# Gate weights carried in the gathered token rows of the MoE stage: wider `xn_rows`, a ten-slot `xg` ring, and the separate gate gather removed

A Trainium2 kernel in raw Bass, reviewed for correctness before it was run.

## The reference

~~~python
import numpy as np
import jax
import jax.numpy as jnp
def _softmax(x, axis=-1):
    return jax.nn.softmax(x, axis=axis)
def _gelu(x):
    return jax.nn.gelu(x, approximate=True)
def _silu(x):
    return jax.nn.silu(x)
def _sigmoid(x):
    return jax.nn.sigmoid(x)
def _layernorm(x, axis=-1, eps=1e-05):
    m = jnp.mean(x, axis=axis, keepdims=True)
    v = jnp.var(x, axis=axis, keepdims=True)
    return (x - m) / jnp.sqrt(v + eps)
def _scatter_add(tgt, idx, src, axis=0):
    return tgt.at[idx].add(src)
def _segment_sum(src, seg, n):
    return jax.ops.segment_sum(src, seg, n)
kernel_name = 'mk_xattn_ffn_d1_seqx_r4_7cc1a6'
def setup_inputs(seed: int=0):
    np.random.seed(seed)
    _w = jnp.asarray
    def _rec_inputs():
        import jax
        import jax.numpy as jnp
        _rk = jax.random.key(seed)
        x = 7.22e-05 + 1 * jax.random.normal(jax.random.fold_in(_rk, 1), (4, 1024, 256), jnp.float32)
        _lenS = 1024 - jax.random.randint(jax.random.fold_in(_rk, 7), (4,), 0, max(1, 1024 // 4) + 1, jnp.int32)
        _lenS2 = 77 - jax.random.randint(jax.random.fold_in(_rk, 8), (4,), 0, max(1, 77 // 4) + 1, jnp.int32)
        _ctx_1024P = jax.random.normal(jax.random.fold_in(_rk, 11), (4, 16, 256), jnp.float32)
        _ctx_1024c = jax.random.dirichlet(jax.random.fold_in(_rk, 511), 0.3 * jnp.ones((16,), jnp.float32), (4, 77))
        _ctx_1024t = jnp.einsum('bsk,bkd->bsd', _ctx_1024c, _ctx_1024P)
        _ctx_1024t = _ctx_1024t * jax.lax.rsqrt(jnp.mean(jnp.square(_ctx_1024t)) + 1e-12) * 0.953939
        ctx_1024 = 4.13588e-05 + 0.999923 * (_ctx_1024t + 0.3 * jax.random.normal(jax.random.fold_in(_rk, 611), (4, 77, 256), jnp.float32))
        return (x, ctx_1024)
    x, ctx_1024 = _rec_inputs()
    def _L0_xattn_setup():
        import jax, jax.numpy as jnp
        import numpy as np
        INPUTQ_DIM = 256
        EMBED_DIM = 256
        NUM_HEADS = 16
        HEAD_DIM = EMBED_DIM // NUM_HEADS
        def _xavier(key, shape):
            fan_out, fan_in = shape
            limit = float(np.sqrt(6.0 / (fan_in + fan_out)))
            return jax.random.uniform(key, shape, jnp.float32, -limit, limit)
        key = jax.random.key(seed)
        ks = jax.random.split(key, 5)
        B, Nq, N = (4, 512, 512)
        return {'input_q': jax.random.normal(ks[0], (B, Nq, INPUTQ_DIM), jnp.float32), 'input_kv': jax.random.normal(ks[1], (B, N, EMBED_DIM), jnp.float32), 'w_q': _xavier(ks[2], (EMBED_DIM, INPUTQ_DIM)), 'b_q': jnp.zeros((EMBED_DIM,), jnp.float32), 'w_kv': _xavier(ks[3], (2 * EMBED_DIM, EMBED_DIM)), 'b_kv': jnp.zeros((2 * EMBED_DIM,), jnp.float32), 'w_out': _xavier(ks[4], (INPUTQ_DIM, EMBED_DIM)), 'b_out': jnp.zeros((INPUTQ_DIM,), jnp.float32)}
    _L0_xattn_all = _L0_xattn_setup()
    _L0_xattn_in = {k: v for k, v in _L0_xattn_all.items() if k in ('w_q', 'b_q', 'w_kv', 'b_kv', 'w_out', 'b_out')}
    del _L0_xattn_all
    def _L0_ffn_setup():
        import jax, jax.numpy as jnp
        import numpy as np
        TOP_K = 2
        CAP_FACTOR = 1.25
        EPS = 1.1920929e-07
        key = jax.random.key(seed)
        ks = jax.random.split(key, 6)
        B, S, D, E, H = (8, 512, 256, 8, 1024)
        return {'hidden_states': jax.random.normal(ks[0], (B, S, D), jnp.float32), 'wg': jax.random.normal(ks[1], (D, E), jnp.float32) * 0.02, 'fc1_w': jax.random.normal(ks[2], (E, H, D), jnp.float32) * 0.02, 'fc1_b': jnp.zeros((E, H), jnp.float32), 'fc2_w': jax.random.normal(ks[3], (E, H, D), jnp.float32) * 0.02, 'fc2_b': jnp.zeros((E, D), jnp.float32), 'ln_gamma': jnp.ones((D,), jnp.float32), 'ln_beta': jnp.zeros((D,), jnp.float32)}
    _L0_ffn_all = _L0_ffn_setup()
    _L0_ffn_in = {k: v for k, v in _L0_ffn_all.items() if k in ('wg', 'fc1_w', 'fc1_b', 'fc2_w', 'fc2_b', 'ln_gamma', 'ln_beta')}
    del _L0_ffn_all
    return {'x': x, 'ctx_1024': ctx_1024, 'L0_xattn_w_q': _L0_xattn_in['w_q'], 'L0_xattn_b_q': _L0_xattn_in['b_q'], 'L0_xattn_w_kv': _L0_xattn_in['w_kv'], 'L0_xattn_b_kv': _L0_xattn_in['b_kv'], 'L0_xattn_w_out': _L0_xattn_in['w_out'], 'L0_xattn_b_out': _L0_xattn_in['b_out'], 'L0_ffn_wg': _L0_ffn_in['wg'], 'L0_ffn_fc1_w': _L0_ffn_in['fc1_w'], 'L0_ffn_fc1_b': _L0_ffn_in['fc1_b'], 'L0_ffn_fc2_w': _L0_ffn_in['fc2_w'], 'L0_ffn_fc2_b': _L0_ffn_in['fc2_b'], 'L0_ffn_ln_gamma': _L0_ffn_in['ln_gamma'], 'L0_ffn_ln_beta': _L0_ffn_in['ln_beta']}
def reference(x, ctx_1024, L0_xattn_w_q, L0_xattn_b_q, L0_xattn_w_kv, L0_xattn_b_kv, L0_xattn_w_out, L0_xattn_b_out, L0_ffn_wg, L0_ffn_fc1_w, L0_ffn_fc1_b, L0_ffn_fc2_w, L0_ffn_fc2_b, L0_ffn_ln_gamma, L0_ffn_ln_beta):
    import jax
    import jax.numpy as jnp
    def _L0_xattn_ref(input_q, input_kv, w_q, b_q, w_kv, b_kv, w_out, b_out):
        import jax, jax.numpy as jnp
        import numpy as np
        INPUTQ_DIM = 256
        EMBED_DIM = 256
        NUM_HEADS = 16
        HEAD_DIM = EMBED_DIM // NUM_HEADS
        def _xavier(key, shape):
            fan_out, fan_in = shape
            limit = float(np.sqrt(6.0 / (fan_in + fan_out)))
            return jax.random.uniform(key, shape, jnp.float32, -limit, limit)
        B, N, _ = input_kv.shape
        _, Nq, _ = input_q.shape
        H, Dh = (NUM_HEADS, HEAD_DIM)
        q = (input_q @ w_q.T + b_q).reshape(B, Nq, H, Dh).transpose(0, 2, 1, 3)
        kv = (input_kv @ w_kv.T + b_kv).reshape(B, N, H, 2 * Dh).transpose(0, 2, 1, 3)
        k, v = (kv[..., :Dh], kv[..., Dh:])
        scores = jnp.einsum('bhqd,bhkd->bhqk', q, k) / jnp.sqrt(jnp.float32(Dh))
        attn = jax.nn.softmax(scores, axis=-1)
        values = jnp.einsum('bhqk,bhkd->bhqd', attn, v)
        values = values.transpose(0, 2, 1, 3).reshape(B, Nq, EMBED_DIM)
        out = values @ w_out.T + b_out
        return out
    def _L0_ffn_ref(hidden_states, wg, fc1_w, fc1_b, fc2_w, fc2_b, ln_gamma, ln_beta):
        import jax, jax.numpy as jnp
        import numpy as np
        TOP_K = 2
        CAP_FACTOR = 1.25
        EPS = 1.1920929e-07
        B, S, D = hidden_states.shape
        E = wg.shape[1]
        N = B * S
        k = TOP_K
        C = k * int(CAP_FACTOR * ((N + E - 1) // E))
        x = hidden_states.reshape(N, D)
        scores = jax.nn.softmax(x @ wg, axis=-1)
        gates, idx = jax.lax.top_k(scores, k)
        gates = gates / jnp.clip(jnp.sum(gates, -1, keepdims=True), EPS)
        masks = jax.nn.one_hot(idx, E, dtype=jnp.int32)
        counts = masks.sum(0)
        offsets = jnp.concatenate([jnp.zeros((1, E), jnp.int32), jnp.cumsum(counts, 0)[:-1]], 0)
        loc = jnp.cumsum(masks, 0) - 1 + offsets[None]
        loc_sel = (loc * masks).sum(-1)
        keep = loc_sel < C
        gates = gates * keep.astype(gates.dtype)
        pos = jnp.where(keep, idx * C + loc_sel, E * C)
        xk = jnp.broadcast_to(x[:, None, :], (N, k, D)).reshape(N * k, D)
        buf = jnp.zeros((E * C + 1, D), x.dtype).at[pos.reshape(-1)].set(xk)
        disp = buf[:E * C].reshape(E, C, D)
        h = jax.nn.silu(jnp.einsum('ecd,ehd->ech', disp, fc1_w) + fc1_b[:, None, :])
        y = jnp.einsum('ech,ehd->ecd', h, fc2_w) + fc2_b[:, None, :]
        ybuf = jnp.concatenate([y.reshape(E * C, D), jnp.zeros((1, D), y.dtype)], 0)
        combined = jnp.sum(gates[..., None] * ybuf[pos], axis=1)
        res = hidden_states + combined.reshape(B, S, D)
        mu = jnp.mean(res, -1, keepdims=True)
        var = jnp.var(res, -1, keepdims=True)
        return (res - mu) * jax.lax.rsqrt(var + 1e-05) * ln_gamma + ln_beta
    x = x + _L0_xattn_ref(_layernorm(x, axis=-1), ctx_1024, L0_xattn_w_q, L0_xattn_b_q, L0_xattn_w_kv, L0_xattn_b_kv, L0_xattn_w_out, L0_xattn_b_out)
    x = x + _L0_ffn_ref(_layernorm(x, axis=-1), L0_ffn_wg, L0_ffn_fc1_w, L0_ffn_fc1_b, L0_ffn_fc2_w, L0_ffn_fc2_b, L0_ffn_ln_gamma, L0_ffn_ln_beta)
    return x
_drawn_inputs = setup_inputs
def setup_inputs(seed=0):
    import zlib
    import numpy as np
    out = dict(_drawn_inputs(seed))
    spreads = {'L0_xattn_b_q': (0.0, 0.541),
     'L0_xattn_b_kv': (0.0, 0.1),
     'L0_xattn_b_out': (0.0, 0.1),
     'L0_ffn_fc1_b': (0.0, 0.696),
     'L0_ffn_fc2_b': (0.0, 0.1),
     'L0_ffn_ln_gamma': (1.0, 0.2),
     'L0_ffn_ln_beta': (0.0, 0.1)}
    factors = {}
    for name, (base, spread) in spreads.items():
        noise = np.random.default_rng([zlib.crc32(name.encode()), seed]).standard_normal(out[name].shape)
        drawn = base * np.exp(spread * noise) if base else spread * noise
        out[name] = jnp.asarray(drawn.astype(out[name].dtype))
    for name, factor in factors.items():
        out[name] = (out[name] * factor).astype(out[name].dtype)
    return out
~~~

## The kernel before

This version passed the check below.

Parts that the change does not touch are left out, as marked.

~~~python
import concourse.bass as bass
from concourse import mybir
from contextlib import ExitStack
def xattn_moe_kernel(nc, x, ctxT, wqT, bq, wkT, bk, wvT, bv, woT, bo, wg, w1T, b1T, w2, b2, gamma, beta, out):
    f32, f32r, bf16, i32 = mybir.dt.float32, mybir.dt.float32r, mybir.dt.bfloat16, mybir.dt.int32
    ALU, ACT, AX = mybir.AluOpType, mybir.ActivationFunctionType, mybir.AxisListType.X
    ds = bass.ds
    P = 128
    N, D = x.shape
    NT = N // P
    DC = D // P
    _, NB, NK = ctxT.shape
    TPB = NT // NB
    NH, DH = 16, 16
    HH = NH // 2
    KC = HH // 2 * NK
    KH = HH * NK
    NJ = 5
    JW = 124
    JS = JW - 1
    VW = P + HH
    assert JS * (NJ - 1) + JW == KH
    NE, _, HID = w1T.shape
    HJ = HID // P
    CAP = 2 * int(1.25 * ((N + NE - 1) // NE))
    NS = NE * CAP // P
    NST = NS // 2
    SPE = CAP // (2 * P)
    NR = 2
    NC = NR * NT
    EPS_LN, EPS_GATE = 1e-5, 1.1920929e-07
    SCALE = float(DH) ** -0.5
    PAIRS = NT // 2
    xn_rows = nc.dram_tensor("xn_rows", [N, D], f32, kind="Internal").ap()
    sum_rows = nc.dram_tensor("sum_rows", [N + 4 * P, D], f32, kind="Internal").ap()
    gate_rows = nc.dram_tensor("gate_rows", [P * NC, 1], f32, kind="Internal").ap()
    x_t = x.rearrange("(t p) d -> p t d", p=P)
    xn_t = xn_rows.rearrange("(t p) d -> p t d", p=P)
    out_t = out.rearrange("(t p) d -> p t d", p=P)
    sum_t = sum_rows[0:N, :].rearrange("(t p) d -> p t d", p=P)
    def wait(engine, sem, value):
        if not isinstance(value, int) or value > 0:
            engine.wait_ge(sem, value)
    def in_register(engine, value):
        return value if isinstance(value, int) else engine.snap(value)
    def within(t, n):
        return not isinstance(t, int) or 0 <= t < n
    def row(ap):
        return ap.rearrange("(a n) -> a n", a=1).to_broadcast([P, ap.shape[0]])
    sems = {}
    root, only_attn, only_moe = ExitStack(), ExitStack(), ExitStack()
    with root:
        def sb(name, shape, dt=f32, where=root):
            return where.enter_context(nc.sbuf_tensor(name, shape, dt))
        X = sb("X", [P, NT, D])
        w1raw = sb("w1raw", [P, DC, HID])
        w2raw = sb("w2raw", [P, HJ, D])
        ident = sb("ident", [P, P])
        logits = sb("logits", [P, NT, NE])
        gates = sb("gates", [P, NR, NT])
        tokens_e = sb("tokens_e", [P, NE], i32)
        slot_ids = sb("slot_ids", [P, NST, 3, 2], i32)
        b1_sb = sb("b1_sb", [P, NE * HJ])
        b1_now = sb("b1_now", [P, 2, HJ])
        silu_warm = sb("silu_warm", [P, 1])
        minus_half = sb("minus_half", [P, 4])
        upper = sb("upper", [P, P], bf16)
        gamma_sb, beta_sb = sb("gamma_sb", [P, D]), sb("beta_sb", [P, D])
        ones_bf = sb("ones_bf", [P, P], bf16)
        iota_lo = sb("iota_lo", [P, P], bf16)
        iota_hi = sb("iota_hi", [P, NS], bf16)
        my_row = sb("my_row", [P, 1])
        A = only_attn
        KH_hi = sb("KH_hi", [P, NB * 2 * KH], f32r, A)
        KH_lo = sb("KH_lo", [P, NB * 2 * KH], f32r, A)
        VB = sb("VB", [JW, NB * 2 * NJ * VW], f32, A)
# ... lines 77 to 102 left out
        S = ExitStack()
# ... lines 104 to 128 left out
        CH = 8
# ... lines 130 to 132 left out
        sid = sb("sid", [P, NS], f32, A)
        empty = sb("empty", [P, NS], f32, A)
        above = sb("above", [P, NS], f32, A)
        attn_top = nc.sbuf_bytes_remaining
        A.close()
        M = only_moe
        w1_hi, w1_lo = sb("w1_hi", [P, 2, DC, HID], f32r, M), sb("w1_lo", [P, 2, DC, HID], f32r, M)
        w2_hi, w2_lo = sb("w2_hi", [P, 2, HJ, D], f32r, M), sb("w2_lo", [P, 2, HJ, D], f32r, M)
        b2_sb = sb("b2_sb", [P, NE, D], f32, M)
        xg = sb("xg", [P, SPE, 2, D], f32, M)
        xT_hi, xT_lo = sb("xT_hi", [P, 2, DC, 2 * P], f32r, M), sb("xT_lo", [P, 2, DC, 2 * P], f32r, M)
        hraw = sb("hraw", [P, 4, 2, 2 * P], f32, M)
        h_hi, h_lo = sb("h_hi", [P, 2, HJ, 2 * P], f32r, M), sb("h_lo", [P, 2, HJ, 2 * P], f32r, M)
        y_sb = sb("y_sb", [P, 2, 2, D], f32, M)
        gate_s = sb("gate_s", [P, 2 * SPE, 2], f32, M)
        M.close()
        C = ExitStack()
        GT = 2
        NG = NT // GT
        RING = 4
        res = sb("res", [P, NT, D], f32, C)
        z = sb("z", [P, NT, D], f32, C)
        st_d, mv_d = sb("st_d", [P, RING, GT, 6], f32, C), sb("mv_d", [P, RING, GT, 2], f32, C)
        var_d, rstd_d, nmr_d = (sb(n, [P, RING, GT], f32, C) for n in ("var_d", "rstd_d", "nmr_d"))
        C.close()
        banks = root.enter_context(nc.psum_tensor("banks", [P, 8, 512], f32))
        PT, PV, TR, PJ = 4, 5, 6, 7
        QB, LB = 0, 1
        XT, YB = 4, 5
# ... lines 162 to 173 left out
        ).split():
            sems[name] = root.enter_context(nc.semaphore(name))
        def sem(name):
            return sems[name]
        def dma_sem(name):
            return root.enter_context(nc.semaphore(name))
        load_x = [dma_sem(f"load_x{i}") for i in range(4)]
        load_small, load_wq, load_wkv, load_wo = sem("load_small"), sem("load_wq"), sem("load_wkv"), sem("load_wo")
        load_ctx, load_wg, load_b1, load_b2 = sem("load_ctx"), sem("load_wg"), sem("load_b1"), sem("load_b2")
        load_gb, load_w1, load_w2 = sem("load_gb"), sem("load_w1"), sem("load_w2")
        xn_stored = [dma_sem(f"xn_stored{u}") for u in range(2)]
        gathered = [dma_sem(f"gathered{u}") for u in range(SPE)]
        scattered = [dma_sem(f"scattered{u}") for u in range(2)]
        load_gate = [dma_sem(f"load_gate{u}") for u in range(2)]
        load_res = [dma_sem(f"load_res{u}") for u in range(RING)]
        stored = dma_sem("stored")
        block = root.enter_context(nc.Block())
        def attention_steps(engine, step, spread=None):
            for i in (0, 1, 2):
                for u in (0, 1):
                    step(i, u)
                    if spread is not None and 2 * i + u < NB - 1:
                        spread(2 * i + u + 1)
# ... lines 197 to 224 left out
        ST_ROWS = 2 * P
        FEW_FROM = 3
        EARLY, LATE = slice(0, NT - 4), slice(NT - 4, NT)
        V_BANKS = [(PT, PV, TR, PJ)] * 2 + [(TR, PJ)] * 2
# ... lines 229 to 236 left out
        def _(sp):
# ... lines 238 to 247 left out
            sp.wait_ge(sem("zero_made"), 1)
            sp.dma_start(sum_rows[N:N + 4 * P, :].rearrange("(q p) d -> p q d", p=P),
                         zero_row[:].unsqueeze(1).to_broadcast([P, 4, D])).then_inc(sem("trash_zeroed"), 16)
            sp.dma_start(gamma_sb[:], row(gamma)).then_inc(load_gb, 16)
            sp.dma_start(beta_sb[:], row(beta)).then_inc(load_gb, 16)
            def store_xn(i, u):
                if within(2 * i + u - 3, NT):
                    sp.wait_ge(sem("xn2_made"), 2 * i + u - 2)
                    for rows in (xn_t, sum_t):
                        sp.dma_start(rows[:, ds(2 * i + u - 3, 1), :].rearrange("p a d -> p (a d)"),
                                     xn2[:, 1 - u, :]).then_inc(xn_stored[1 - u], 16)
            attention_steps(sp, store_xn)
            sp.wait_ge(sem("logits_made"), NT)
            sp.dma_start(b2_sb[:], b2.rearrange("(a e) d -> a e d", a=1).to_broadcast([P, NE, D])).then_inc(load_b2, 16)
            with sp.Fori(1, NE) as e:
                sp.wait_ge(sem("w_hi_made"), 4 * e - 2)
                sp.wait_ge(sem("w_lo_made"), 4 * e - 2)
                sp.dma_start(w1raw[:], w1T[ds(e, 1)].rearrange("a (c p) h -> p (a c) h", p=P)).then_inc(load_w1, 16)
                sp.wait_ge(sem("w_hi_made"), 4 * e)
                sp.wait_ge(sem("w_lo_made"), 4 * e)
                sp.dma_start(w2raw[:], w2[ds(e, 1)].rearrange("a (j p) d -> p (a j) d", p=P)).then_inc(load_w2, 16)
            sp.wait_ge(scattered[0], 32 * (NST // 2))
            sp.wait_ge(scattered[1], 32 * (NST // 2))
            for g in range(NG + 8):
                if within(g, NG):
                    c, t = g % RING, slice(g * GT, (g + 1) * GT)
                    wait(sp, load_res[c], 16 * (g // RING))
                    sp.dma_start(res[:, t, :], sum_t[:, t, :]).then_inc(load_res[c], 16)
                if within(g - 8, NG):
# ... lines 277 to 281 left out
        def _(pool):
            g = nc.gpsimd
            g.memset(ident[:], 0.0).then_inc(sem("cleared"), 1)
            g.memset(key_of_row[:], 0.0).then_inc(sem("cleared"), 1)
            g.memset(head_of_feature[:], 1.0).then_inc(sem("cleared"), 1)
# ... lines 287 to 314 left out
            def spread_lo(b):
                for f in range(DC):
                    g.tensor_tensor(KH_lo[:, (b * 2 + f) * KH:(b * 2 + f + 1) * KH].rearrange("p (h k) -> p h k", k=NK),
                                    kT_lo[:, f, b * NK:(b + 1) * NK].unsqueeze(1).to_broadcast([P, HH, NK]),
                                    head_of_feature[:].unsqueeze(2).to_broadcast([P, HH, NK]),
                                    ALU.mult).then_inc(sem("k_lo_made"), 1)
            rstd_first(0)
            pool.wait_ge(sem("kT_split"), 2 * DC)
# ... lines 323 to 345 left out
            def bias(j):
                if within(j, PAIRS):
                    pool.wait_ge(sem("xn1_made"), 2 * j + 2)
                    for v in range(2):
                        xt = X[:, ds(2 * j + v, 1), :].rearrange("p a d -> p (a d)")
                        g.tensor_tensor(xt, xt, bo_sb[:], ALU.add).then_inc(sem("x_biased"), 1)
            pool.wait_ge(load_small, 16 * 4)
            bias(0)
            def centre(out, tile, mean, name):
                rows = X[:, ds(tile, 1), :].rearrange("p a d -> p (a d)")
                g.tensor_tensor(out, rows, mean.to_broadcast([P, D]), ALU.subtract).then_inc(sem(name), 1)
            def scale(out, rstd, name):
                g.tensor_tensor(out, out, rstd.to_broadcast([P, D]), ALU.mult).then_inc(sem(name), 1)
            def step(i, u):
                t = 2 * i + u
# ... lines 361 to 369 left out
                if within(t - 2, NT):
                    pool.wait_ge(sem("var2_made"), t - 1)
                    g.tensor_tensor(rstd2[:, u:u + 1], var2[:, u:u + 1], minus_half[:, 0:1], ALU.pow)\
                        .then_inc(sem("rstd2_made"), 1)
                    wait(pool, sem("xn2T_done"), t - 3)
                    wait(pool, xn_stored[u], 32 * (i - 1))
                    centre(xn2[:, u, :], t - 2, mv2[:, u, 0:1], "xn2_centred")
                    pool.wait_ge(sem("rstd2_made"), t - 1)
                    pool.wait_ge(sem("xn2_centred"), t - 1)
                    scale(xn2[:, u, :], rstd2[:, u:u + 1], "xn2_made")
                if u == 0:
                    bias(i + 1)
                    rstd_first(i + 2)
            attention_steps(pool, step)
            AHEAD = SPE - 1
            def gather(st):
                if within(st, NST):
                    u = st % SPE
                    wait(pool, sem("rows_transposed"), st - SPE + 1)
                    for q in range(2):
                        g.indirect_dma_start(xg[:, u, q, :], None, xn_rows,
                                             bass.IndirectOffsetOnAxis(ap=slot_ids[:, st, 0, q:q + 1], axis=0),
                                             bounds_check=N - 1, oob_is_err=False).then_inc(gathered[u], 16)
            def gather_gates(st):
                if within(st, NST):
                    u, k = st % 2, st % (2 * SPE)
                    wait(pool, load_gate[u], 32 * (st // 2))
                    wait(pool, sem("y_scaled"), st + 1 - 2 * SPE)
                    for q in range(2):
                        g.indirect_dma_start(gate_s[:, k, q:q + 1], None, gate_rows,
                                             bass.IndirectOffsetOnAxis(ap=slot_ids[:, st, 2, q:q + 1], axis=0),
                                             bounds_check=P * NC - 1, oob_is_err=False).then_inc(load_gate[u], 16)
            def scatter(st):
                if within(st, NST):
                    u = st % 2
                    wait(pool, scattered[1 - u], 32 * ((st + 1) // 2))
                    pool.wait_ge(sem("y_scaled"), st + 1)
                    for q in range(2):
                        g.indirect_dma_start(sum_rows, bass.IndirectOffsetOnAxis(ap=slot_ids[:, st, 1, q:q + 1], axis=0),
                                             y_sb[:, u, q, :], None, bounds_check=N + 4 * P - 1, oob_is_err=False,
                                             compute_op=ALU.add).then_inc(scattered[u], 16)
            def split_first_quarter(n):
                pool.wait_ge(load_w1 if n < 2 else load_w2, 16)
# ... lines 413 to 421 left out
            for k in range(NC // CH):
                pool.wait_ge(sem("onehot_made"), 2 * k + 1)
                wait(pool, sem("placed"), CH * (k - 1))
                g.tensor_tensor(oh_id[:, k % 2, :, 1, :], oh_hi[:, k % 2],
                                col_no[:, k * CH:(k + 1) * CH].unsqueeze(2).to_broadcast([P, CH, NS]), ALU.mult)\
                    .then_inc(sem("column_made"), 1)
            pool.wait_ge(sem("ids_made"), 1)
            for u in range(2):
                pool.wait_ge(xn_stored[u], 32 * PAIRS)
            gather(0)
            gather(1)
            pool.wait_ge(load_gb, 32)
            pool.wait_ge(sem("trash_zeroed"), 16)
            pool.wait_ge(sem("gates_stored"), 16)
            pool.wait_ge(sem("ids_made"), 3)
            gather_gates(0)
            for st in range(2, AHEAD):
                gather(st)
            for st in range(NST + 2):
                gather(st + AHEAD)
                gather_gates(st + 1)
                scatter(st - 2)
                if st < NT:
                    g.tensor_tensor(X[:, st, :], X[:, st, :], beta_sb[:], ALU.add).then_inc(sem("beta_added"), 1)
            def combine(j, c):
                s = RING * j + c
                if within(s, NG):
                    pool.wait_ge(sem("var3_made"), s + 1)
                    g.tensor_tensor(rstd_d[:, c, :], var_d[:, c, :], minus_half[:, 0:GT], ALU.pow)\
                        .then_inc(sem("rstd3_made"), 1)
                if within(s - 2, NG):
                    for q in range(GT):
                        pool.wait_ge(sem("z_made"), GT * (s - 2) + q + 1)
                        zt = z[:, ds((s - 2) * GT + q, 1), :].rearrange("p a d -> p (a d)")
                        g.tensor_tensor(zt, zt, gamma_sb[:], ALU.mult).then_inc(sem("z_scaled"), 1)
            combine_steps(pool, combine)
        @block.scalar
        def _(act):
# ... lines 460 to 465 left out
            act.wait_ge(sem("wg_cleared"), 1)
            act.dma_start(wg_sb[:, :, 0:NE], wg.rearrange("(c p) e -> p c e", p=P)).then_inc(load_wg, 16)
            act.wait_ge(load_small, 16 * 4)
            for f in range(DC):
# ... lines 470 to 472 left out
            act.wait_ge(sem("masks_made"), 3)
            a.activation(key_of_row_r[:], key_of_row[:], ACT.Copy).then_inc(sem("key_rows_made"), 1)
            act.wait_ge(load_wq, 16)
            a.activation(wq_hi[:], wq_sb[:], ACT.Copy).then_inc(sem("w_hi_ready"), 1)
            def first_layernorm(j):
                if within(j, PAIRS):
# ... lines 479 to 488 left out
            act.wait_ge(sem("v_made"), NB)
            a.activation(v_hi[:], v_sb[:], ACT.Copy).then_inc(sem("v_hi_made"), 1)
            queries(0)
            act.wait_ge(load_wo, 16)
            a.activation(wo_hi[:], wo_sb[:], ACT.Copy).then_inc(sem("w_hi_ready"), 1)
            def router_exp(part, tiles):
                act.wait_ge(sem("router_shifted"), part + 1)
                a.activation(score[:, tiles, :], score[:, tiles, :], ACT.Exp).then_inc(sem("router_exp"), 1)
            def step(i, u):
# ... lines 498 to 500 left out
                def probs_transposed(n):
                    if within(t - 1, NT):
# ... lines 503 to 505 left out
                        a.activation(probsT[:, j0:j0 + w, :].rearrange("r j q -> r (j q)"),
                                     banks[0:JW, PT, 0:w * P], ACT.Copy).then_inc(sem("pT_made"), 1)
                def exp(f):
                    if within(t, NT):
                        act.wait_ge(sem("shifted"), 2 * t + f + 1)
                        e = probs[:, u, f * KH:(f + 1) * KH]
                        a.activation(e, e, ACT.Exp, scale=SCALE).then_inc(sem("probs_made"), 1)
                probs_transposed(0)
                if within(t - 2, NT):
# ... lines 515 to 530 left out
                if within(t - 3, NT):
# ... lines 532 to 534 left out
                    a.activation(logits[:, ds(t - 3, 1), :].rearrange("p a e -> p (a e)"), banks[:, PJ, 256:256 + NE],
                                 ACT.Copy).then_inc(sem("logits_made"), 1)
            attention_steps(act, step)
            router_exp(1, LATE)
            def rows_of_chunk(k):
                act.wait_ge(sem("onehot_made"), 2 * k + 1)
                wait(act, sem("placed"), CH * (k - 1))
                a.activation(oh_id[:, k % 2, :, 0, :], oh_hi[:, k % 2], ACT.Copy, scale=my_row[:, 0:1])\
                    .then_inc(sem("row_made"), 1)
            def split_quarter(e, par, n):
                wait(act, sem("fc2_done"), SPE * (e - 1))
                wait(act, load_w1 if n < 2 else load_w2, 16 * (e + 1))
                hi, lo, raw = w_parts(par, n)
                a.activation(hi, raw, ACT.Copy).then_inc(sem("w_hi_made"), 1)
            def rows_hi(gq, c):
                if within_st(gq, c):
                    act.wait_ge(sem("rows_transposed"), 10 * gq + c + 1)
                    a.activation(xT_hi[:, c % 2].rearrange("p c t -> p (c t)"), banks[:, XT, :], ACT.Copy)\
                        .then_inc(sem("xT_hi_made"), 1)
            for n in range(4):
                split_quarter(0, 0, n)
            for k in range(NC // CH):
                rows_of_chunk(k)
            a.activation(silu_warm[:], my_row[:], ACT.Silu)
            act.wait_ge(sem("gates_made"), 1)
            act.dma_start(gate_rows.rearrange("(p c) a -> p (c a)", p=P), gates[:].rearrange("p r t -> p (r t)"))\
                .then_inc(sem("gates_stored"), 16)
            act.wait_ge(sem("ids_made"), 3)
            rows_hi(0, 0)
            def scale_results(gq, c):
                if within_st(gq, c):
                    act.wait_ge(load_gate[c % 2], 32 * (5 * gq + c // 2 + 1))
                    act.wait_ge(sem("y_made"), 10 * gq + c + 1)
                    for q in range(2):
                        y = y_sb[:, c % 2, q, :]
                        m = a.activation(y, y, ACT.Copy, scale=gate_s[:, c % (2 * SPE), q:q + 1])
                    m.then_inc(sem("y_scaled"), 1)
            def expert_step(gq, c):
                rows_hi(gq, c + 1)
                if within_st(gq, c):
                    st = 10 * gq + c
                    for j in range(HJ):
                        if j % 2 == 0:
                            wait(act, sem("h_lo_made"), 4 * (st - 1) + j // 2 + 1)
                            act.wait_ge(sem("fc1_done"), 4 * st + j // 2 + 1)
                        a.activation(hraw[:, j // 2, j % 2, :], banks[:, j // 2, (j % 2) * 256:(j % 2 + 1) * 256],
# ... lines 581 to 598 left out
        def _(pe):
# ... lines 600 to 616 left out
            def spread(b, banks_of):
# ... lines 618 to 620 left out
                for j in range(NJ):
                    n = b * NJ + j
                    wait(pe, sem("v_placed"), n + 1 - len(banks_of))
                    o, picked = banks[0:JW, banks_of[n % len(banks_of)], 0:D], rows[:, j * JS:j * JS + JW]
                    t_.matmul(o, picked, v_hi[:, b, :], start=True, stop=False)
                    t_.matmul(o, picked, v_lo[:, b, :], start=False, stop=True).then_inc(sem("v_rows_done"), 1)
            def first_layernorm(j):
                if within(j, PAIRS):
# ... lines 629 to 652 left out
            def step(i, u):
# ... lines 654 to 689 left out
                def weigh_values(n):
                    if within(t - 1, NT):
# ... lines 692 to 694 left out
                        if n == 0:
                            wait(pe, sem("vals_made"), t - 1)
                        pe.wait_ge(sem("pT_made"), 4 * (t - 1) + n + 1)
                        for j in range(j0, j0 + w):
# ... lines 699 to 705 left out
                if within(t - 2, NT):
                    pe.wait_ge(sem("vals_made"), t - 1)
                    wait(pe, sem("xn2T_made"), t - 3)
                    for c in range(DC):
                        m = t_.transpose(banks[:, TR, c * P:(c + 1) * P], vals[:, c * P:(c + 1) * P], ident[:])
# ... lines 711 to 721 left out
                if within(t - 2, NT):
                    pe.wait_ge(sem("valsT_hi_made"), t - 1)
                    pe.wait_ge(sem("valsT_lo_made"), t - 1)
                    wait(pe, sem("logits_made"), t - 3)
                    for c in range(DC):
                        m = mm3(banks[:, PJ, 0:D], valsT_hi[:, c, :], valsT_lo[:, c, :], wo_hi[:, c, :], wo_lo[:, c, :],
# ... lines 728 to 755 left out
            pe.wait_ge(sem("route_consts"), 9)
            pe.wait_ge(sem("sel_made"), 2 * NR)
            flat = sel[:].rearrange("p r t e -> p (r t e)")
            t_.matmul(banks[:, 0, :], ones_bf[:], sel[:].rearrange("p r t e -> p e (r t)"), start=True, stop=True).then_inc(sem("counted"), 1)
            t_.matmul(banks[:, 1, :], upper[:], flat, start=True, stop=True).then_inc(sem("counted"), 1)
            for n in range(NC):
# ... lines 762 to 766 left out
                t_.matmul(banks[:, 2, 0:2 * NS], oh_lo[:, w, c, :], oh_id[:, w, c].rearrange("p a s -> p (a s)"),
                          start=(n == 0), stop=(n == NC - 1)).then_inc(sem("placed"), 1)
            def transpose_rows(gq, c):
                if within_st(gq, c):
                    st = 10 * gq + c
                    u = c % SPE
                    pe.wait_ge(gathered[u], 32 * (2 * gq + c // SPE + 1))
                    wait(pe, sem("xT_hi_made"), st)
                    wait(pe, sem("xT_lo_made"), st)
                    for q in range(2):
                        for k in range(DC):
                            m = t_.transpose(banks[:, XT, k * 256 + q * P:k * 256 + (q + 1) * P],
                                             xg[:, u, q, k * P:(k + 1) * P], ident[:])
                    m.then_inc(sem("rows_transposed"), 1)
            def if_tokens(e, before, products):
                if before < FEW_FROM * ST_ROWS:
                    products(True)
                    return
                with pe.If(pe.value_load(tokens_e[0:1, ds(e, 1)], min_val=0, max_val=NR * N) < before + 1):
                    products(False)
                with pe.Else():
                    products(True)
            def fc1(gq, c):
                st, u, w = 10 * gq + c, c % 2, (c // SPE) % 2
                e = 2 * gq + c // SPE
                def columns(used):
# ... lines 793 to 796 left out
                    for j in range(HJ):
                        if j % 2 == 0:
                            wait(pe, sem("h_made"), HJ * (st - 1) + j + 2)
                        hs, o = slice(j * P, (j + 1) * P), banks[:, j // 2, (j % 2) * 256:(j % 2 + 1) * 256]
                        if used:
# ... lines 802 to 810 left out
            def fc2(gq, c):
                st, u, w = 10 * gq + c, c % 2, (c // SPE) % 2
                e = 2 * gq + c // SPE
                def half(q, used):
                    qs, o = slice(q * P, (q + 1) * P), banks[:, YB + u, q * D:(q + 1) * D]
                    if q == 0:
                        pe.wait_ge(sem("w_hi_made"), 4 * e + 4)
                        pe.wait_ge(sem("w_lo_made"), 4 * e + 4)
                        wait(pe, sem("y_made"), st - 1)
                        if not used:
                            pe.wait_ge(sem("h_lo_made"), 4 * (st + 1))
# ... lines 822 to 847 left out
        def _(dve):
# ... lines 849 to 932 left out
            def step(i, u):
# ... lines 934 to 943 left out
                def shift(f):
# ... lines 945 to 951 left out
                    if within(t, NT):
                        dve.wait_ge(sem("max_made"), 2 * t + f + 1)
                        wait(dve, sem("pT_made"), 4 * (t - 2) + 2 * f + 2)
                        v.tensor_tensor(probs[:, u, f * KH:(f + 1) * KH].rearrange("p (c h k) -> p c h k", c=2, k=NK),
                                        s, rowmax[:, f, :].rearrange("p (c h) -> p c h", c=2).unsqueeze(3)
# ... lines 957 to 967 left out
                if within(t - 2, NT):
# ... lines 969 to 972 left out
                    xt = X[:, ds(t - 2, 1), :].rearrange("p a d -> p (a d)")
                    v.tensor_tensor(xt, banks[:, PJ, 0:D], xt, ALU.add).then_inc(sem("x2_made"), 1)
                elif u == 0 and within(i + 2, PAIRS):
                    dve.wait_ge(sem("st1_made"), 2 * i + 6)
# ... lines 977 to 1004 left out
            def top_two(part, tiles):
# ... lines 1006 to 1010 left out
                then(v.tensor_reduce(tsum[:, tiles], lg, AX, ALU.max))
                v.tensor_tensor(sc, lg, over_e(tsum[:, tiles]), ALU.subtract).then_inc(sem("router_shifted"), 1)
                dve.wait_ge(sem("router_exp"), part + 1)
                then(v.tensor_reduce(tsum[:, tiles], sc, AX, ALU.add))
                then(v.reciprocal(trec[:, tiles], tsum[:, tiles]))
                then(v.tensor_tensor(sc2, sc, over_e(trec[:, tiles]), ALU.mult))
                for r in range(NR):
# ... lines 1018 to 1020 left out
                    then(v.tensor_reduce(tpick[:, r, tiles], wh, AX, ALU.max))
                    v.tensor_tensor(sel[:, r, tiles], wh, over_e(tpick[:, r, tiles]), ALU.is_equal)\
                        .then_inc(sem("sel_made"), 1)
                    if r == 0:
                        dve.wait_ge(sem("sel_made"), NR * part + 1)
                        then(v.scalar_tensor_tensor(sc2, sel[:, 0, tiles], -2.0, sc2, ALU.mult, ALU.add))
            dve.wait_ge(sem("route_consts"), 9)
            top_two(0, EARLY)
            top_two(1, LATE)
            dve.wait_ge(sem("counted"), 2)
            then(v.tensor_tensor_scan(scan_e[:].rearrange("p e c -> p (e c)"),
                                      keep_going[:].rearrange("p e c -> p (e c)"),
                                      banks[:, 0, :], 0.0, ALU.mult, ALU.add))
            v.tensor_copy(tokens_e[:], scan_e[:, :, NC - 1])\
                .then_inc(sem("tokens_counted"), 1)
            flat_place = place[:].rearrange("p r t e -> p (r t) e")
            then(v.tensor_tensor(flat_place, banks[:, 1, :].rearrange("p (c e) -> p c e", e=NE),
                                 scan_e[:].rearrange("p e c -> p c e"), ALU.add))
            then(v.tensor_tensor(flat_place, flat_place, sel[:].rearrange("p r t e -> p (r t) e"), ALU.mult))
# ... lines 1040 to 1049 left out
            for k in range(NC // CH):
                w, cols = k % 2, slice(k * CH, (k + 1) * CH)
                wait(dve, sem("placed"), CH * (k - 1))
                v.tensor_tensor(oh_hi[:, w], iota_hi[:].unsqueeze(1).to_broadcast([P, CH, NS]),
                                slot_hi[:, cols].unsqueeze(2).to_broadcast([P, CH, NS]), ALU.is_equal)\
                    .then_inc(sem("onehot_made"), 1)
                v.tensor_tensor(oh_lo[:, w], iota_lo[:].unsqueeze(1).to_broadcast([P, CH, P]),
                                slot_lo[:, cols].unsqueeze(2).to_broadcast([P, CH, P]), ALU.is_equal)\
                    .then_inc(sem("onehot_made"), 1)
            then(v.tensor_tensor(tsum[:], tmax[:, 0, :], tmax[:, 1, :], ALU.add))
            then(v.tensor_scalar_max(tsum[:], tsum[:], EPS_GATE))
            then(v.reciprocal(trec[:], tsum[:]))
            then(v.tensor_tensor(gates[:], tmax[:], trec[:].unsqueeze(1).to_broadcast([P, NR, NT]), ALU.mult))
            gflat = gates[:].rearrange("p r t -> p (r t)")
            v.tensor_tensor(gflat, gflat, kept[:], ALU.mult).then_inc(sem("gates_made"), 1)
            dve.wait_ge(sem("placed"), NC)
            tab = banks[:, 2, 0:2 * NS]
            pair = "p (s q) -> p s q"
            then(v.tensor_copy(empty[:], tab[:, NS:2 * NS]))
            then(v.scalar_tensor_tensor(sid[:], empty[:], float(P), tab[:, 0:NS], ALU.mult, ALU.add))
            then(v.tensor_scalar(above[:], sid[:], float(N + P), -float(N), ALU.is_ge, ALU.mult))
            then(v.tensor_tensor(sid[:], sid[:], above[:], ALU.add))
            v.tensor_scalar(slot_ids[:, :, 0, :], sid[:].rearrange(pair, q=2), -float(P), 0.0, ALU.add, ALU.max)\
                .then_inc(sem("ids_made"), 1)
            then(v.scalar_tensor_tensor(above[:], empty[:], 0.0, trash[:].rearrange("p s q -> p (s q)"),
                                        ALU.is_equal, ALU.mult))
            v.scalar_tensor_tensor(slot_ids[:, :, 1, :], sid[:].rearrange(pair, q=2), -float(P),
                                   above[:].rearrange(pair, q=2), ALU.add, ALU.add).then_inc(sem("ids_made"), 1)
            dve.wait_ge(sem("ids_made"), 2)
            then(v.scalar_tensor_tensor(sid[:], tab[:, 0:NS], float(NC), empty[:], ALU.mult, ALU.add))
            v.tensor_scalar(slot_ids[:, :, 2, :], sid[:].rearrange(pair, q=2), -1.0, 0.0, ALU.add, ALU.max)\
                .then_inc(sem("ids_made"), 1)
            def rows_lo(gq, c):
                if within_st(gq, c):
                    dve.wait_ge(sem("xT_hi_made"), 10 * gq + c + 1)
                    v.tensor_tensor(xT_lo[:, c % 2].rearrange("p c t -> p (c t)"), banks[:, XT, :],
                                    xT_hi[:, c % 2].rearrange("p c t -> p (c t)").bitcast(f32), ALU.subtract)\
                        .then_inc(sem("xT_lo_made"), 1)
            dve.wait_ge(sem("ids_made"), 3)
            rows_lo(0, 0)
            dve.wait_ge(load_b2, 16)
            def expert_step(gq, c):
                if within_st(gq, c - 2):
                    st, u = 10 * gq + c - 2, c % 2
                    e = 2 * gq + (c - 2) // SPE
                    dve.wait_ge(sem("fc2_done"), st + 1)
                    wait(dve, scattered[u], 32 * (5 * gq + (c - 2) // 2))
                    v.tensor_tensor(y_sb[:, u], banks[:, YB + u, :].rearrange("p (q d) -> p q d", d=D),
                                    b2_sb[:, ds(e, 1), :].to_broadcast([P, 2, D]), ALU.add).then_inc(sem("y_made"), 1)
                rows_lo(gq, c + 1)
                if within_st(gq, c):
                    st, u = 10 * gq + c, c % 2
                    for n in range(HJ // 2):
# ... lines 1103 to 1105 left out
                        if n == 0:
                            wait(dve, sem("fc2_done"), st - 1)
                        v.tensor_copy(hi, raw).then_inc(sem("h_hi_made"), 1)
                        dve.wait_ge(sem("h_hi_made"), 4 * st + n + 1)
                        v.tensor_tensor(lo, raw, hi.bitcast(f32), ALU.subtract).then_inc(sem("h_lo_made"), 1)
                e, n = 2 * gq + c // SPE + 1, c % SPE - 1
                if n >= 0 and within(e, NE):
                    par = (c // SPE + 1) % 2
                    wait(dve, sem("fc2_done"), SPE * (e - 1))
                    dve.wait_ge(sem("w_hi_made"), 4 * e + n + 1)
                    if n == 0:
                        v.tensor_copy(b1_now[:, par, :], b1_sb[:, ds(e * HJ, HJ)]).then_inc(sem("b1_copied"), 1)
                    hi, lo, raw = w_parts(par, n)
                    v.tensor_tensor(lo, raw, hi.bitcast(f32), ALU.subtract).then_inc(sem("w_lo_made"), 1)
# ... lines 1120 to 1122 left out
            def combine(j, c):
# ... lines 1124 to 1129 left out
                if within(s - 1, NG):
                    r = (c - 1) % RING
                    dve.wait_ge(sem("rstd3_made"), s)
                    v.scalar_tensor_tensor(nmr_d[:, r, :], mv_d[:, r, :, 0], -1.0, rstd_d[:, r, :],
                                           ALU.mult, ALU.mult).then_inc(sem("nmr_made"), 1)
                if within(s, NG):
                    dve.wait_ge(sem("st3_made"), GT * (s + 1))
                if within(s - 4, NG):
                    t = ds((s - 4) * GT, GT)
                    dve.wait_ge(sem("z_scaled"), GT * (s - 3))
                    v.tensor_tensor(z[:, t, :], z[:, t, :], X[:, t, :], ALU.add).then_inc(sem("out_made"), 1)
                if within(s, NG):
                    for q in range(GT):
# ... lines 1143 to 1146 left out
_OUT_SHAPE = (4, 1024, 256)
def kernel(**inputs):
# ... lines 1149 to 1180 left out
    for name, a in data.items():
        a = np.ascontiguousarray(a)
        arrays[f"in_{name}"] = a
        args.append(nc.dram_tensor(f"in_{name}", a.shape, mb.dt.from_np(a.dtype), kind="ExternalInput").ap())
    out = nc.dram_tensor("out", [x.shape[0] * x.shape[1], x.shape[2]], mb.dt.float32, kind="ExternalOutput").ap()
# ... lines 1186 to 1189 left out
~~~

## The change

The change drops the per-slot indirect gather of gate values and its third slot-id table. Each normalised token row in `xn_rows` is widened by eight columns holding that token's gate for every expert, so the gather that fetches the row also brings the gate. ACT then scales the expert result by column `D + e` of the gathered row. Because the row must now survive until its result is scaled, the `xg` ring grows from five to ten slots, and the gate arithmetic moves ahead of the slot placement so that it can be stored early.

~~~diff
--- before.py
+++ after.py
@@ -26,17 +26,18 @@
     NS = NE * CAP // P
     NST = NS // 2
     SPE = CAP // (2 * P)
     NR = 2
+    W = D + NE
+    XR = 2 * SPE
     NC = NR * NT
     EPS_LN, EPS_GATE = 1e-5, 1.1920929e-07
     SCALE = float(DH) ** -0.5
     PAIRS = NT // 2
-    xn_rows = nc.dram_tensor("xn_rows", [N, D], f32, kind="Internal").ap()
+    xn_rows = nc.dram_tensor("xn_rows", [N, W], f32, kind="Internal").ap()
     sum_rows = nc.dram_tensor("sum_rows", [N + 4 * P, D], f32, kind="Internal").ap()
-    gate_rows = nc.dram_tensor("gate_rows", [P * NC, 1], f32, kind="Internal").ap()
     x_t = x.rearrange("(t p) d -> p t d", p=P)
-    xn_t = xn_rows.rearrange("(t p) d -> p t d", p=P)
+    xn_t = xn_rows.rearrange("(t p) w -> p t w", p=P)
     out_t = out.rearrange("(t p) d -> p t d", p=P)
     sum_t = sum_rows[0:N, :].rearrange("(t p) d -> p t d", p=P)
     def wait(engine, sem, value):
         if not isinstance(value, int) or value > 0:
@@ -58,9 +59,11 @@
         ident = sb("ident", [P, P])
         logits = sb("logits", [P, NT, NE])
         gates = sb("gates", [P, NR, NT])
         tokens_e = sb("tokens_e", [P, NE], i32)
-        slot_ids = sb("slot_ids", [P, NST, 3, 2], i32)
+        slot_ids = sb("slot_ids", [P, NST, 2, 2], i32)
+        gate_e = sb("gate_e", [P, NT, NE])
+        gate_2 = sb("gate_2", [P, NT, NE])
         b1_sb = sb("b1_sb", [P, NE * HJ])
         b1_now = sb("b1_now", [P, 2, HJ])
         silu_warm = sb("silu_warm", [P, 1])
         minus_half = sb("minus_half", [P, 4])
@@ -138,14 +141,13 @@
         M = only_moe
         w1_hi, w1_lo = sb("w1_hi", [P, 2, DC, HID], f32r, M), sb("w1_lo", [P, 2, DC, HID], f32r, M)
         w2_hi, w2_lo = sb("w2_hi", [P, 2, HJ, D], f32r, M), sb("w2_lo", [P, 2, HJ, D], f32r, M)
         b2_sb = sb("b2_sb", [P, NE, D], f32, M)
-        xg = sb("xg", [P, SPE, 2, D], f32, M)
+        xg = sb("xg", [P, XR, 2, W], f32, M)
         xT_hi, xT_lo = sb("xT_hi", [P, 2, DC, 2 * P], f32r, M), sb("xT_lo", [P, 2, DC, 2 * P], f32r, M)
         hraw = sb("hraw", [P, 4, 2, 2 * P], f32, M)
         h_hi, h_lo = sb("h_hi", [P, 2, HJ, 2 * P], f32r, M), sb("h_lo", [P, 2, HJ, 2 * P], f32r, M)
         y_sb = sb("y_sb", [P, 2, 2, D], f32, M)
-        gate_s = sb("gate_s", [P, 2 * SPE, 2], f32, M)
         M.close()
         C = ExitStack()
         GT = 2
         NG = NT // GT
@@ -183,9 +185,8 @@
         load_gb, load_w1, load_w2 = sem("load_gb"), sem("load_w1"), sem("load_w2")
         xn_stored = [dma_sem(f"xn_stored{u}") for u in range(2)]
         gathered = [dma_sem(f"gathered{u}") for u in range(SPE)]
         scattered = [dma_sem(f"scattered{u}") for u in range(2)]
-        load_gate = [dma_sem(f"load_gate{u}") for u in range(2)]
         load_res = [dma_sem(f"load_res{u}") for u in range(RING)]
         stored = dma_sem("stored")
         block = root.enter_context(nc.Block())
         def attention_steps(engine, step, spread=None):
@@ -253,9 +254,9 @@
             def store_xn(i, u):
                 if within(2 * i + u - 3, NT):
                     sp.wait_ge(sem("xn2_made"), 2 * i + u - 2)
                     for rows in (xn_t, sum_t):
-                        sp.dma_start(rows[:, ds(2 * i + u - 3, 1), :].rearrange("p a d -> p (a d)"),
+                        sp.dma_start(rows[:, ds(2 * i + u - 3, 1), 0:D].rearrange("p a d -> p (a d)"),
                                      xn2[:, 1 - u, :]).then_inc(xn_stored[1 - u], 16)
             attention_steps(sp, store_xn)
             sp.wait_ge(sem("logits_made"), NT)
             sp.dma_start(b2_sb[:], b2.rearrange("(a e) d -> a e d", a=1).to_broadcast([P, NE, D])).then_inc(load_b2, 16)
@@ -384,22 +385,14 @@
             AHEAD = SPE - 1
             def gather(st):
                 if within(st, NST):
                     u = st % SPE
-                    wait(pool, sem("rows_transposed"), st - SPE + 1)
+                    wait(pool, sem("rows_transposed"), st - XR + 1)
+                    wait(pool, sem("y_scaled"), st - XR + 1)
                     for q in range(2):
-                        g.indirect_dma_start(xg[:, u, q, :], None, xn_rows,
+                        g.indirect_dma_start(xg[:, st % XR, q, :], None, xn_rows,
                                              bass.IndirectOffsetOnAxis(ap=slot_ids[:, st, 0, q:q + 1], axis=0),
                                              bounds_check=N - 1, oob_is_err=False).then_inc(gathered[u], 16)
-            def gather_gates(st):
-                if within(st, NST):
-                    u, k = st % 2, st % (2 * SPE)
-                    wait(pool, load_gate[u], 32 * (st // 2))
-                    wait(pool, sem("y_scaled"), st + 1 - 2 * SPE)
-                    for q in range(2):
-                        g.indirect_dma_start(gate_s[:, k, q:q + 1], None, gate_rows,
-                                             bass.IndirectOffsetOnAxis(ap=slot_ids[:, st, 2, q:q + 1], axis=0),
-                                             bounds_check=P * NC - 1, oob_is_err=False).then_inc(load_gate[u], 16)
             def scatter(st):
                 if within(st, NST):
                     u = st % 2
                     wait(pool, scattered[1 - u], 32 * ((st + 1) // 2))
@@ -427,20 +420,18 @@
                     .then_inc(sem("column_made"), 1)
             pool.wait_ge(sem("ids_made"), 1)
             for u in range(2):
                 pool.wait_ge(xn_stored[u], 32 * PAIRS)
+            pool.wait_ge(sem("gates_stored"), 16)
             gather(0)
             gather(1)
             pool.wait_ge(load_gb, 32)
             pool.wait_ge(sem("trash_zeroed"), 16)
-            pool.wait_ge(sem("gates_stored"), 16)
-            pool.wait_ge(sem("ids_made"), 3)
-            gather_gates(0)
+            pool.wait_ge(sem("ids_made"), 2)
             for st in range(2, AHEAD):
                 gather(st)
             for st in range(NST + 2):
                 gather(st + AHEAD)
-                gather_gates(st + 1)
                 scatter(st - 2)
                 if st < NT:
                     g.tensor_tensor(X[:, st, :], X[:, st, :], beta_sb[:], ALU.add).then_inc(sem("beta_added"), 1)
             def combine(j, c):
@@ -552,23 +543,22 @@
                     a.activation(xT_hi[:, c % 2].rearrange("p c t -> p (c t)"), banks[:, XT, :], ACT.Copy)\
                         .then_inc(sem("xT_hi_made"), 1)
             for n in range(4):
                 split_quarter(0, 0, n)
+            act.wait_ge(sem("gates_made"), 1)
+            act.dma_start(xn_t[:, :, D:W], gate_e[:]).then_inc(sem("gates_stored"), 16)
             for k in range(NC // CH):
                 rows_of_chunk(k)
             a.activation(silu_warm[:], my_row[:], ACT.Silu)
-            act.wait_ge(sem("gates_made"), 1)
-            act.dma_start(gate_rows.rearrange("(p c) a -> p (c a)", p=P), gates[:].rearrange("p r t -> p (r t)"))\
-                .then_inc(sem("gates_stored"), 16)
-            act.wait_ge(sem("ids_made"), 3)
+            act.wait_ge(sem("ids_made"), 2)
             rows_hi(0, 0)
             def scale_results(gq, c):
                 if within_st(gq, c):
-                    act.wait_ge(load_gate[c % 2], 32 * (5 * gq + c // 2 + 1))
+                    e = 2 * gq + c // SPE
                     act.wait_ge(sem("y_made"), 10 * gq + c + 1)
                     for q in range(2):
                         y = y_sb[:, c % 2, q, :]
-                        m = a.activation(y, y, ACT.Copy, scale=gate_s[:, c % (2 * SPE), q:q + 1])
+                        m = a.activation(y, y, ACT.Copy, scale=xg[:, c % XR, q, ds(D + e, 1)])
                     m.then_inc(sem("y_scaled"), 1)
             def expert_step(gq, c):
                 rows_hi(gq, c + 1)
                 if within_st(gq, c):
@@ -775,9 +765,9 @@
                     wait(pe, sem("xT_lo_made"), st)
                     for q in range(2):
                         for k in range(DC):
                             m = t_.transpose(banks[:, XT, k * 256 + q * P:k * 256 + (q + 1) * P],
-                                             xg[:, u, q, k * P:(k + 1) * P], ident[:])
+                                             xg[:, c % XR, q, k * P:(k + 1) * P], ident[:])
                     m.then_inc(sem("rows_transposed"), 1)
             def if_tokens(e, before, products):
                 if before < FEW_FROM * ST_ROWS:
                     products(True)
@@ -1026,8 +1016,15 @@
                         then(v.scalar_tensor_tensor(sc2, sel[:, 0, tiles], -2.0, sc2, ALU.mult, ALU.add))
             dve.wait_ge(sem("route_consts"), 9)
             top_two(0, EARLY)
             top_two(1, LATE)
+            then(v.tensor_tensor(tsum[:], tmax[:, 0, :], tmax[:, 1, :], ALU.add))
+            then(v.tensor_scalar_max(tsum[:], tsum[:], EPS_GATE))
+            then(v.reciprocal(trec[:], tsum[:]))
+            then(v.tensor_tensor(gates[:], tmax[:], trec[:].unsqueeze(1).to_broadcast([P, NR, NT]), ALU.mult))
+            v.tensor_tensor(gate_2[:], sel[:, 1], gates[:, 1, :].unsqueeze(2).to_broadcast([P, NT, NE]), ALU.mult)
+            then(v.tensor_tensor(gate_e[:], sel[:, 0], gates[:, 0, :].unsqueeze(2).to_broadcast([P, NT, NE]), ALU.mult))
+            v.tensor_tensor(gate_e[:], gate_e[:], gate_2[:], ALU.add).then_inc(sem("gates_made"), 1)
             dve.wait_ge(sem("counted"), 2)
             then(v.tensor_tensor_scan(scan_e[:].rearrange("p e c -> p (e c)"),
                                       keep_going[:].rearrange("p e c -> p (e c)"),
                                       banks[:, 0, :], 0.0, ALU.mult, ALU.add))
@@ -1055,14 +1052,8 @@
                     .then_inc(sem("onehot_made"), 1)
                 v.tensor_tensor(oh_lo[:, w], iota_lo[:].unsqueeze(1).to_broadcast([P, CH, P]),
                                 slot_lo[:, cols].unsqueeze(2).to_broadcast([P, CH, P]), ALU.is_equal)\
                     .then_inc(sem("onehot_made"), 1)
-            then(v.tensor_tensor(tsum[:], tmax[:, 0, :], tmax[:, 1, :], ALU.add))
-            then(v.tensor_scalar_max(tsum[:], tsum[:], EPS_GATE))
-            then(v.reciprocal(trec[:], tsum[:]))
-            then(v.tensor_tensor(gates[:], tmax[:], trec[:].unsqueeze(1).to_broadcast([P, NR, NT]), ALU.mult))
-            gflat = gates[:].rearrange("p r t -> p (r t)")
-            v.tensor_tensor(gflat, gflat, kept[:], ALU.mult).then_inc(sem("gates_made"), 1)
             dve.wait_ge(sem("placed"), NC)
             tab = banks[:, 2, 0:2 * NS]
             pair = "p (s q) -> p s q"
             then(v.tensor_copy(empty[:], tab[:, NS:2 * NS]))
@@ -1074,19 +1065,15 @@
             then(v.scalar_tensor_tensor(above[:], empty[:], 0.0, trash[:].rearrange("p s q -> p (s q)"),
                                         ALU.is_equal, ALU.mult))
             v.scalar_tensor_tensor(slot_ids[:, :, 1, :], sid[:].rearrange(pair, q=2), -float(P),
                                    above[:].rearrange(pair, q=2), ALU.add, ALU.add).then_inc(sem("ids_made"), 1)
-            dve.wait_ge(sem("ids_made"), 2)
-            then(v.scalar_tensor_tensor(sid[:], tab[:, 0:NS], float(NC), empty[:], ALU.mult, ALU.add))
-            v.tensor_scalar(slot_ids[:, :, 2, :], sid[:].rearrange(pair, q=2), -1.0, 0.0, ALU.add, ALU.max)\
-                .then_inc(sem("ids_made"), 1)
             def rows_lo(gq, c):
                 if within_st(gq, c):
                     dve.wait_ge(sem("xT_hi_made"), 10 * gq + c + 1)
                     v.tensor_tensor(xT_lo[:, c % 2].rearrange("p c t -> p (c t)"), banks[:, XT, :],
                                     xT_hi[:, c % 2].rearrange("p c t -> p (c t)").bitcast(f32), ALU.subtract)\
                         .then_inc(sem("xT_lo_made"), 1)
-            dve.wait_ge(sem("ids_made"), 3)
+            dve.wait_ge(sem("ids_made"), 2)
             rows_lo(0, 0)
             dve.wait_ge(load_b2, 16)
             def expert_step(gq, c):
                 if within_st(gq, c - 2):
~~~

## The check

The check is the build for the chip, then a run in the instruction-level simulator with its race detector on. The run must end, and the outputs must be finite and agree with the reference within bounds. The ways it can end:

A. it passes
B. a data race: two accesses to the same memory (SBUF, PSUM or DRAM) that nothing orders, a PSUM bank conflict among them
C. a semaphore race: a wait that different increments can meet, or an increment or clear that is not ordered with a wait and can change what the wait sees
D. deadlock or hang: instructions wait on each other for ever, whether the build finds the cycle, the simulator stops, or the run times out
E. NaN or inf turns up in an output or on the way
F. wrong values: finite, but they differ from the reference by more than the check allows
G. a read of memory that was never written or still holds another tile's data, or an access out of bounds
H. the build refuses the kernel: no space, an operand or instruction that the hardware rules do not allow, or a check of the builder such as low-precision accumulation
I. the chip stops the program with an error

## The review, before the run

Sizes: N=4096, NT=32, NE=8, CAP=1280, NST=40, SPE=5, W=264, XR=10, AHEAD=4.

**Semaphore `gathered[u]` (least trusted).** The buffer ring has ten slots, but the semaphores still number five, with `u = st % SPE`. Each gather issues two DMAs of +16. PE waits `gathered[u] >= 32 * (2 * gq + c // SPE + 1)`.
- The old wait was `rows_transposed >= st - 4`. It proved that PE had consumed gather st-5 before gather st reused the semaphore. The new waits are both at `st - XR + 1 = st - 9`, which protects the slot but not the semaphore.
- Trace of Pool: gathers 0 to 3 are issued in the prologue and gather 4 in loop trip 0. Trip 1 issues gather(5), whose waits have value -4 and are skipped. `scatter(-2)` and `scatter(-1)` are out of range, and the beta adds wait for nothing.
- So gather(5) adds to `gathered[0]` with nothing ordering it after gather(0)'s completion or PE's wait for 32. One half of gather 0 plus one half of gather 5 also makes 32.
- Gather(6) against gather(1) on `gathered[1]` is the same, because `scatter(0)` comes after gather(6) in trip 2.
- From gather(7) on, the earlier `scatter(s-7)` waits on `y_scaled`. If PE transposes c+1 before fc2 of c-1, that covers gather s-5, but the PE step is not shown.
- The old code guarded exactly this elsewhere. `wait(sp, load_res[c], 16 * (g // RING))` protects only a semaphore, since `res` has a region per group. `wait(pool, load_gate[u], 32 * (st // 2))` did the same on the Pool queue. The Trainium skill's DMA page says two in-flight DMAs sharing a semaphore can satisfy a wait early, and asks for one semaphore per in-flight slot.

**Register-held scale pointer.** `scale=xg[:, c % XR, q, ds(D + e, 1)]` is dynamic inside the expert loop. The existing code copies `b1_sb[:, ds(e * HJ, HJ)]` to `b1_now`, apparently to give ACT a static bias address. The builder may refuse a dynamic scalar pointer, and nothing visible settles it.

**`xg` slots.** Readers are the PE transposes and the ACT scale. Gather st waits for both to finish st-10. Safe.

**`xn_rows`.** SP writes columns 0:D and ACT writes D:W, so the bytes are disjoint. Pool waits `xn_stored` and `gates_stored` before gather(0). Every row is fully written.

**SBUF.** Root is about 57.0 KB and the MoE stage about 148.1 KB, some 205.1 KB against about 212,800 bytes. It fits. Gathers 0 and 1 touch only 128 bytes more than before. The other moved buffers are first written after `ids_made` 2 or through gather(0). The hidden attention layout leaves a small overlap risk.

**DVE order.** `sel[:, 1]` is read after several `then` waits on later DVE instructions. `gate_2` relies on the same in-order completion, as `scale_results` already does on ACT with one increment for two activations. `tsum`, `trec` and `tmax` are free by then.

**`ids_made`.** There are two increments, and every shown wait is lowered to 2 or stays at 1. Bank 2 is read for the last time before the second increment.

**Deadlock.** `gates_made` no longer depends on placement. ACT stores the gates before `rows_of_chunk`, and Pool waits for the store after its column loop. No cycle.

**Values.** `gate_e` picks g0 or g1 by expert. Dropped tokens never enter a slot, so omitting `kept` is harmless. Empty slots fetch row 0 and scatter to trash rows. `e = 2 * gq + c // SPE` and `c % XR` also hold for negative c. Numerics are otherwise unchanged.

Chances: A 16%, B 8%, C 52%, D 1%, E 1%, F 2%, G 1%, H 18%, I 1%.

Forecast: C.

## The result

The version failed with a semaphore race.

~~~text
SemaphoreRace: PE (I-4054) waits for semaphore $213 gathered0 >= 32, which can be met by Pool (I-540) (incremented it to 16), Pool (I-543) (incremented it to 32) and also by Pool (I-574) (incremented it to 48), Pool (I-577) (incremented it to 64): on hardware the wait may pass after either.
~~~

## The repair

A later version passed the same check. Against the failing version:

~~~diff
--- before.py
+++ after.py
@@ -380,19 +380,19 @@
                     scale(xn2[:, u, :], rstd2[:, u:u + 1], "xn2_made")
                 if u == 0:
                     bias(i + 1)
                     rstd_first(i + 2)
             attention_steps(pool, step)
             AHEAD = SPE - 1
             def gather(st):
                 if within(st, NST):
                     u = st % SPE
-                    wait(pool, sem("rows_transposed"), st - XR + 1)
+                    wait(pool, sem("rows_transposed"), st - SPE + 1)
                     wait(pool, sem("y_scaled"), st - XR + 1)
                     for q in range(2):
                         g.indirect_dma_start(xg[:, st % XR, q, :], None, xn_rows,
                                              bass.IndirectOffsetOnAxis(ap=slot_ids[:, st, 0, q:q + 1], axis=0),
                                              bounds_check=N - 1, oob_is_err=False).then_inc(gathered[u], 16)
             def scatter(st):
                 if within(st, NST):
                     u = st % 2
                     wait(pool, scattered[1 - u], 32 * ((st + 1) // 2))
~~~

## Why

The change gave `xg` ten slots (`XR = 2 * SPE`) but left five semaphores: `gathered = [dma_sem(f"gathered{u}") for u in range(SPE)]`, indexed by `u = st % SPE`. Gathers st and st-5 now write different slots but still add to the same semaphore.

Before the change, one line did two jobs. `wait(pool, sem("rows_transposed"), st - SPE + 1)` held gather st until PE had transposed step st-5. That freed the slot, and it also proved that PE's wait for gather st-5 on the shared semaphore had already passed. The change relaxed the line to `st - XR + 1`, which is right for a ten-slot buffer but drops the second job.

The message follows by counting. Each `gather` issues two DMAs of 16. `gathered[0]` is raised only by gathers 0, 5, 10 and so on. Its first two increments (I-540 to 16, I-543 to 32) are therefore gather(0), and the next two (I-574 to 48, I-577 to 64) are gather(5). On PE, `pe.wait_ge(gathered[u], 32 * (2 * gq + c // SPE + 1))` equals 32 on `gathered[0]` only for step 0.

Nothing that Pool waits for between them depends on gather(0) having landed or on PE's wait for it (the waits on `load_gb`, `trash_zeroed` and `ids_made` do not). With SPE = 5, AHEAD is 4. Gathers 0 to 3 are issued in the prologue, gather(4) in loop trip 0 and gather(5) in trip 1. For gather(5) both waits have the value 5 - 10 + 1 = -4, and the helper skips values that are not positive. `scatter(-2)` and `scatter(-1)` fail `within`, and the beta additions wait for nothing. Gather(5) can be in flight while PE still waits for gather(0), so a partly finished gather(0) plus part of gather(5) can also reach 32.

By the same count, gather(6) is unordered against gather(1) on `gathered[1]`, because it precedes `scatter(0)` in trip 2. The message names only `gathered0`.

The repair restores `st - SPE + 1` in the `rows_transposed` wait and changes no other line. Gather(5) now waits for `rows_transposed >= 1`. PE gives that increment with the last transpose of step 0, which comes after its wait for 32. In general, gather st waits for st-4 transposes, so PE has passed its wait for gather st-5. This is a cure, because gather(5)'s increments can no longer be in flight before PE's wait for gather(0) has passed.

The restored wait also covers the transposes of step st-10, so slot reuse is still safe on PE's side. `wait(pool, sem("y_scaled"), st - XR + 1)`, unchanged, still protects the slot against ACT's later read of the gate. The wider rows, the early gate store and the dynamic `scale` operand have no part in the fault: they stand unchanged in the version that passed.

Ten semaphores with a matching PE wait value should be another repair (not run). Whether gathers from 7 on were also unordered in the failing version is not settled, since the PE step order is left out.

## On a chip

Yes, it could do harm: PE could transpose `xg` rows before gather(0) has fully landed, giving wrong values with no error. This rests on the Trainium skill's DMA page, which says that two DMAs in flight on one semaphore can satisfy a wait early and reports stale reads measured on trn2. How often it would happen here is not shown; eight DMAs of gathers 1 to 4 are issued between the two, so some DMA engine would have to lag well behind the others.

## The review in hindsight

The review named the fault and chose the right letter. The deciding step was to separate what the wait protects: both new waits "protects the slot but not the semaphore". It then traced Pool trip by trip and found gather(5) with waits of value -4 and no active scatter, so that half of gather 0 and half of gather 5 "also makes 32". The tool's message shows just these increments.

It strengthened the case with `wait(sp, load_res[c], 16 * (g // RING))`, a wait kept in the code only for a semaphore's sake, since `res` has a region for each group.

The 18% on H goes, as far as the review shows, with the worry that "The builder may refuse a dynamic scalar pointer". The repaired version keeps `scale=xg[:, c % XR, q, ds(D + e, 1)]` and passed, so that worry was unfounded. It was marked as unsettled and did not change the letter chosen.

## What to carry to other kernels

When a ring of buffers is deepened, check that the ring of completion semaphores has the same depth; whether or not it does, find what orders each reuse of a semaphore after the wait on its previous use or after the completion of that use's DMAs. A wait that guards buffer reuse may also be what keeps two DMAs on one semaphore apart, so relaxing it for the buffer can open a race on the count. Work out the first trips with numbers, because waits whose value is zero or less hold nothing back there and can leave early DMAs unordered.
